# A change to a kernel

A Trainium2 kernel in raw Bass. Each change is traced through the code before it is run; then its result is given, and at the end why.

## The kernel

This version passes the check below.

~~~python
from contextlib import ExitStack
import concourse.bass as bass
from concourse import mybir
F32 = mybir.dt.float32
I32 = mybir.dt.int32
ALU = mybir.AluOpType
ACT = mybir.ActivationFunctionType
AX = mybir.AxisListType
BATCH, FIELDS, DIM = 512, 32, 16
HID = 64
P = 128
TILES = BATCH // P
TCOLS = DIM * P
CH = 512
PC = 2 * CH
KT = FIELDS * HID // P
GR = 4
UNIT = 2
UPJ = KT // UNIT
L0U = 2
DENSE = 16
HOT = ((18, 20, 22, 24), (19, 21, 23, 25), (0, 2), (17, 26), (1,))
HP, HOT_C = 125, 10
HOT_TABLES = [t for group in HOT for t in group]
COLD = [t for t in range(FIELDS) if t not in HOT_TABLES]
def hot_place(t):
    return 2 * DIM * (t % 8 // 2), t // 8, t % 2
assert all(len({hot_place(t)[0] for t in group}) == len(group) for group in HOT)
TOP1, TOP2 = 512, 256
M1, M2 = TOP1 // P, TOP2 // P
X0ROWS = FIELDS + DIM
MADE = 3
ZR = 4
PZR = 2
JOBS = ("L1a", "L0b", "L2a", "L1b", "L0c", "L2b")
POOL_UNITS = {"L1a": 2, "L2a": 2, "L1b": 2, "L2b": 2}
POOL_UNITS_LAST = {"L1a": 3, "L2a": 2, "L1b": 2, "L2b": 2}
POOL_AT = {0: (), 1: (5,), 2: (4, 7), 3: (3, 5, 7)}
GATHERS = {"L1a": 10, "L2a": 5, "L1b": 10, "L2b": 7}
GRANULES = {1: (0, 1, 2, 3), 2: (2, 3, 0, 1)}
def layer(job):
    return int(job[1])
class Counts:
    def __init__(self, last):
        self.last = last
        self.jobs = [j for j in JOBS if not (last and j == "L0c")]
        self.share = POOL_UNITS_LAST if last else POOL_UNITS
        self.dve, self.pool, self.mm, at, pat, mat = {}, {}, {}, 0, 0, 0
        self.dve_ends, self.pool_ends = [], []
        for j in self.jobs:
            self.dve[j], self.pool[j] = at, pat
            self.mm[j] = mat
            if layer(j) == 0:
                self.dve_ends += [mat + n + 1 for n in range(L0U)]
                mat += L0U + 1
            else:
                for pos in range(UPJ):
                    (self.pool_ends if pos in POOL_AT[self.share[j]] else self.dve_ends).append(mat + pos + 1)
                mat += UPJ
            at += L0U if layer(j) == 0 else UPJ - self.share[j]
            pat += self.share.get(j, 0)
        self.dve_units, self.pool_units, self.mm_units = at, pat, mat
    def pool_at(self, job):
        return POOL_AT[self.share[job]]
    def units(self, job):
        n = {True: 0, False: 0}
        for pos in range(UPJ):
            on_pool = pos in self.pool_at(job)
            yield pos, GRANULES[layer(job)][pos // 2], pos % 2, on_pool, n[on_pool]
            n[on_pool] += 1
    def job_number(self, job, i):
        return 6 * i + 2 + self.jobs.index(job)
    def dve_before(self, job, i):
        return L0U + i * BODY.dve_units + self.dve[job]
    def pool_before(self, job, i):
        return i * BODY.pool_units + self.pool[job]
    def used(self, job, i, granule):
        return self.mm_before(job, i) + 2 * GRANULES[layer(job)].index(granule) + 2
    def job_end(self, job, i):
        n = L0U if layer(job) == 0 else UPJ - self.share[job]
        return self.dve_before(job, i) + n, self.pool_before(job, i) + self.share.get(job, 0)
    def mm_before(self, job, i):
        return L0U + 1 + i * BODY.mm_units + self.mm[job]
    def mm_end(self, job, i):
        return self.mm_before(job, i) + (L0U + 1 if layer(job) == 0 else UPJ)
    def mm_when_free(self, job, n, on_pool, i):
        mine, before, ring = (self.pool_ends, BODY.pool_ends, PZR) if on_pool else (self.dve_ends, BODY.dve_ends, ZR)
        u = (self.pool if on_pool else self.dve)[job] + n - ring
        off = mine[u] if u >= 0 else max(before[u] - BODY.mm_units, -L0U)
        return L0U + 1 + i * BODY.mm_units + off
BODY, LAST = Counts(False), Counts(True)
assert BODY.dve_units % ZR == 0 and BODY.pool_units % PZR == 0
assert sum(GATHERS.values()) == FIELDS
def pair_of(job, i):
    return 2 * i + "abc".index(job[2])
def program(nc, dense_ctx, ids, tables, w_top1, b_top1, w_top2, b_top2, w_top3, w0, w1, w2, out):
    ctx = ExitStack()
    with ctx:
        def sb(name, shape, dt=F32):
            return ctx.enter_context(nc.sbuf_tensor(name, shape, dt))
        def sem(name):
            return ctx.enter_context(nc.semaphore(name))
        x0_dram = nc.dram_tensor("x0_dram", (TILES, X0ROWS, TCOLS), F32)
        w0_h2 = nc.dram_tensor("w0_h2", (FIELDS, 2 * FIELDS, HID), F32)
        w0_m2 = nc.dram_tensor("w0_m2", (X0ROWS, FIELDS, HID), F32)
        idx = sb("idx", [P, FIELDS], I32)
        idx1 = sb("idx1", [P, FIELDS], I32)
        emb = sb("emb", [P, FIELDS * DIM])
        dctx = sb("dctx", [P, DENSE])
        ident = sb("ident", [P, P])
        x0t = sb("x0t", [P, 4, P])
        rep = sb("rep", [P, PC])
        shf = sb("shf", [P, 4, PC])
        bc = sb("bc", [P, 6, GR, PC])
        z = sb("z", [P, ZR, UNIT, PC])
        pz = sb("pz", [P, PZR, UNIT, PC])
        z16 = sb("z16", [P, PC])
        xdup = sb("xdup", [P, 2, PC])
        xs = sb("xs", [P, 2, CH])
        zp = sb("zp", [P, 3, 2, P])
        zin = sb("zin", [P, 3, P])
        dense_t = sb("dense_t", [DENSE, P])
        h1 = sb("h1", [P, M1, P])
        h2 = sb("h2", [P, M2, P])
        yrow = sb("yrow", [1, P])
        w0s = sb("w0s", [P, 4, HID])
        w16s = sb("w16s", [P, HID])
        w0a = pz[:, 1, 0, 0:4 * HID].rearrange("p (t k) -> p t k", k=HID)
        w0b = pz[:, 1, 0, 4 * HID:8 * HID].rearrange("p (t k) -> p t k", k=HID)
        w16a = pz[0:DIM, 1, 0, 8 * HID:9 * HID]
        w16b = pz[0:DIM, 1, 0, 9 * HID:10 * HID]
        bc_flat = bc.rearrange("p s t c -> p (s t c)")
        used = 0
        def borrow(words):
            nonlocal used
            used += words
            assert used <= 6 * GR * PC
            return bc_flat[0:HP, used - words:used]
        ids_bc = borrow(P * FIELDS).bitcast(I32).rearrange("p (b t) -> p b t", t=FIELDS)
        row_no = borrow(2 * HOT_C).bitcast(I32).rearrange("p (k c) -> p k c", k=2)
        hot_c = {t: tables[t].shape[0] // HP for t in HOT_TABLES}
        assert all(tables[t].shape[0] == HP * c and c <= HOT_C for t, c in hot_c.items())
        hot_sizes = sorted(set(hot_c.values()))
        assert len(hot_sizes) <= 2
        hot_rows = {t: borrow(c * DIM).rearrange("p (c d) -> p c d", d=DIM) for t, c in hot_c.items()}
        odd_words = sum(c for t, c in hot_c.items() if t % 2) * 2 * DIM
        hot_odd = borrow(odd_words).rearrange("p (c d) -> p c d", d=2 * DIM)
        odd_at = {}
        for t in HOT_TABLES:
            if t % 2:
                odd_at[t] = sum(hot_c[u] for u in odd_at)
        onehot = {t: borrow(c * P).rearrange("p (c b) -> p c b", b=P) for t, c in hot_c.items()}
        x0r = borrow(PC)[0:FIELDS, :]
        pick = borrow(GR * P)[0:FIELDS, :]
        wl = sb("wl", [P, 2, KT, HID])
        wt1 = sb("wt1", [P, 3, TOP1])
        wt1d = sb("wt1d", [DENSE, TOP1])
        wt2 = sb("wt2", [P, M1, TOP2])
        wt3 = sb("wt3", [P, M2])
        bt1 = sb("bt1", [P, M1])
        bt2 = sb("bt2", [P, M2])
        y_ps = ctx.enter_context(nc.psum_tensor("y_ps", [P, 2, CH], F32))
        x_ps = ctx.enter_context(nc.psum_tensor("x_ps", [P, 2, PC], F32))
        t_ps = ctx.enter_context(nc.psum_tensor("t_ps", [P, 4, P], F32))
        m_ps = ctx.enter_context(nc.psum_tensor("m_ps", [P, 4, P], F32))
        hot_ps = [m_ps[:, :, :], y_ps[:, 1, :].rearrange("p (q b) -> p q b", b=P)]
        ids_loaded = sem("ids_loaded")
        ids1_loaded = sem("ids1_loaded")
        dctx_loaded = sem("dctx_loaded")
        ids_spread = sem("ids_spread")
        hot_loaded = [sem(f"hot_loaded{n}") for n in range(len(HOT))]
        hot_zeroed = sem("hot_zeroed")
        numbered = sem("numbered")
        onehot_made = sem("onehot_made")
        hot_mm = sem("hot_mm")
        hot_shifted = sem("hot_shifted")
        hot_summed = sem("hot_summed")
        gathered = sem("gathered")
        x0_transposed = sem("x0_transposed")
        x0t_ready = sem("x0t_ready")
        x0_stored = sem("x0_stored")
        l0_loaded = [sem(f"l0_loaded{n}") for n in range(L0U)]
        l0_first = [sem(f"l0_first{t}") for t in range(4)]
        x0r_loaded = sem("x0r_loaded")
        pick_ready = sem("pick_ready")
        repeated = sem("repeated")
        first_made = sem("first_made")
        bc_loaded = [sem(f"bc_loaded{n}") for n in range(6)]
        z_made = sem("z_made")
        z16_made = sem("z16_made")
        pz_made = sem("pz_made")
        x_ready = sem("x_ready")
        xdup_ready = sem("xdup_ready")
        xs_ready = sem("xs_ready")
        dsum_done = sem("dsum_done")
        zin_ready = sem("zin_ready")
        h1_mm = sem("h1_mm")
        h1_ready = sem("h1_ready")
        h2_mm = sem("h2_mm")
        h2_ready = sem("h2_ready")
        y_mm = sem("y_mm")
        contracted = sem("contracted")
        y_copied = sem("y_copied")
        y_stored = sem("y_stored")
        dense_transposed = sem("dense_transposed")
        dense_ready = sem("dense_ready")
        zeroed = sem("zeroed")
        ident_ready = sem("ident_ready")
        w0_copied = sem("w0_copied")
        w0_loaded = sem("w0_loaded")
        w0_summed = sem("w0_summed")
        w_loaded = sem("w_loaded")
        wt_loaded = sem("wt_loaded")
        def bc_slot(pair_parity, granule):
            return granule + (4 * pair_parity if granule < 2 else 0)
        def bc_count(job, i, granule):
            second = "abc".index(job[2])
            return 32 * (i + 1) if granule < 2 else 32 * (2 * i + second + 1)
        def parity(job):
            return "abc".index(job[2]) % 2
        made_inc = 32 // (2 * GR)
        zero_list = [zp[:], zin[:], z16[:], w16s[:]]
        block = ctx.enter_context(nc.Block())
        @block.sync
        def _(sp):
            def load_l0(base, loaded=[l0_loaded[t // UNIT] for t in range(4)]):
                sp.dma_start(rep[:, :], bass.AP(x0_dram, base, [[0, 4], [TCOLS, FIELDS], [1, PC]])).then_inc(loaded[0], 16)
                for t in range(4):
                    if t == UNIT:
                        sp.dma_start(z16[0:DIM, :], bass.AP(x0_dram, base + DIM * TCOLS, [[TCOLS, DIM], [1, PC]])).then_inc(loaded[t], 16)
                    sp.dma_start(shf[:, t, :], bass.AP(x0_dram, base + 4 * t * TCOLS,
                                                       [[TCOLS, 4], [TCOLS, FIELDS], [1, PC]])).then_inc(loaded[t], 16)
            def load_bc(base, half, granule):
                slot = bc_slot(half, granule)
                for j in range(2):
                    sp.dma_start(bc[HID * j:HID * (j + 1), slot, :, :],
                                 bass.AP(x0_dram, base + j * TCOLS if j else base, [[0, HID], [2 * TCOLS, GR], [1, PC]])).then_inc(bc_loaded[slot], 16)
            def start(tile, half, granule=0):
                return tile * (X0ROWS * TCOLS) + (half * PC + 2 * GR * granule * TCOLS)
            sp.dma_start(idx[:, :], ids[0:P, :]).then_inc(ids_loaded, 16)
            sp.dma_start(ids_bc, bass.AP(ids.tensor, 0, [[0, HP], [FIELDS, P], [1, FIELDS]])).then_inc(ids_spread, 16)
            for n, group in enumerate(HOT):
                for t in group:
                    sp.dma_start(hot_rows[t], tables[t].rearrange("(p c) d -> p c d", p=HP)).then_inc(hot_loaded[n], 16)
            sp.dma_start(idx1[:, :], ids[P:2 * P, :]).then_inc(ids1_loaded, 16)
            sp.dma_start(w0_h2[:, 0:FIELDS, :], w0).then_inc(w0_copied, 16)
            sp.dma_start(w0_h2[:, FIELDS:2 * FIELDS, :], w0).then_inc(w0_copied, 16)
            sp.dma_start(w0_m2[0:FIELDS, :, :], w0).then_inc(w0_copied, 16)
            sp.dma_start(w0_m2[FIELDS:X0ROWS, :, :], w0[0:DIM, :, :]).then_inc(w0_copied, 16)
            for n, w in enumerate((w1, w2)):
                for j in range(2):
                    sp.dma_start(wl[HID * j:HID * (j + 1), n, :, :],
                                 w.rearrange("(t j) h k -> j h t k", j=2)[j]).then_inc(w_loaded, 16)
            sp.wait_ge(w0_copied, 4 * 16)
            for j in range(4):
                rows = slice(FIELDS * j, FIELDS * (j + 1))
                sp.dma_start(w0a[rows, :, :], bass.AP(w0_h2, j * HID, [[(2 * FIELDS + 1) * HID, FIELDS], [4 * HID, 4], [1, HID]])).then_inc(w0_loaded, 16)
                sp.dma_start(w0b[rows, :, :], bass.AP(w0_m2, j * FIELDS * HID, [[(FIELDS + 1) * HID, FIELDS], [4 * FIELDS * HID, 4], [1, HID]])).then_inc(w0_loaded, 16)
            sp.dma_start(w16a, bass.AP(w0_h2, DIM * HID, [[(2 * FIELDS + 1) * HID, DIM], [1, HID]])).then_inc(w0_loaded, 16)
            sp.dma_start(w16b, bass.AP(w0_m2, DIM * FIELDS * HID, [[(FIELDS + 1) * HID, DIM], [1, HID]])).then_inc(w0_loaded, 16)
            for c in range(2):
                sp.dma_start(wt1[HID * c:HID * (c + 1), :, :], w_top1[0:3 * HID, :].rearrange("(l k) n -> k l n", l=3)).then_inc(wt_loaded, 16)
            sp.dma_start(wt1d[:, :], w_top1[3 * HID:3 * HID + DENSE, :]).then_inc(wt_loaded, 16)
            sp.dma_start(wt2[:, :, :], w_top2.rearrange("(t p) n -> p t n", p=P)).then_inc(wt_loaded, 16)
            with nc.allow_non_contiguous_dma(reason="a few hundred words, once"):
                sp.dma_start(wt3[:, :], w_top3.rearrange("(t p) o -> p (t o)", p=P)).then_inc(wt_loaded, 16)
                sp.dma_start(bt1[:, :], b_top1.rearrange("(t p) -> p t", p=P)).then_inc(wt_loaded, 16)
                sp.dma_start(bt2[:, :], b_top2.rearrange("(t p) -> p t", p=P)).then_inc(wt_loaded, 16)
            sp.wait_ge(x0_stored, 2 * 16)
            sp.wait_ge(zeroed, 1 + len(zero_list))
            sp.dma_start(x0r, bass.AP(x0_dram, 0, [[TCOLS, FIELDS], [1, PC]])).then_inc(x0r_loaded, 16)
            load_l0(start(0, 0), l0_first)
            for g in range(4):
                if g != MADE:
                    load_bc(start(0, 0, g), 0, g)
            def body(i, c):
                if not c.last:
                    sp.wait_ge(gathered, 16 * (len(COLD) + FIELDS * (i + 1)))
                    sp.dma_start(idx[:, :], ids[bass.ds((i + 2) % TILES * P, P), :]).then_inc(ids_loaded, 16)
                sp.wait_ge(contracted, c.mm_before("L1a", i))
                sp.dma_start(dctx[:, :], dense_ctx[bass.ds(i * P, P), :]).then_inc(dctx_loaded, 16)
                load_l0(start(i, 1))
                load_bc(start(i, 1, 0), 1, 0)
                load_bc(start(i, 1, 1), 1, 1)
                for g in (2, 3):
                    sp.wait_ge(contracted, c.used("L2a", i, g))
                    load_bc(start(i, 1, g), 1, g)
                if c.last:
                    return
                sp.wait_ge(x0_stored, 2 * 16 * (i + 2))
                load_l0(start(i + 1, 0))
                sp.wait_ge(contracted, c.mm_end("L2a", i))
                load_bc(start(i + 1, 0, 0), 0, 0)
                load_bc(start(i + 1, 0, 1), 0, 1)
                for g in (2, 3):
                    sp.wait_ge(contracted, c.used("L2b", i, g))
                    load_bc(start(i + 1, 0, g), 0, g)
            with sp.Fori(0, TILES - 1) as i:
                body(i, BODY)
            body(TILES - 1, LAST)
            sp.wait_ge(y_stored, 16 * (TILES + 1))
        @block.gpsimd
        def _(pool):
            pool.memset(ident[:, :], 0.0).then_inc(zeroed, 1)
            for t in zero_list:
                pool.memset(t, 0.0).then_inc(zeroed, 1)
            pool.memset(xs[:, 1, :], 0.0).then_inc(xs_ready, 1)
            pool.memset(dense_t[:, :], 0.0).then_inc(dense_ready, 1)
            pool.wait_ge(zeroed, 1)
            pool.affine_select(out=ident[:, :], in_=ident[:, :], compare_op=ALU.not_equal, fill=1.0,
                               base=0, pattern=[[-1, P]], channel_multiplier=1).then_inc(ident_ready, 1)
            for k, c in enumerate(hot_sizes):
                pool.iota(row_no[:, k, 0:c], pattern=[[1, c]], base=0, channel_multiplier=c).then_inc(numbered, 1)
            def gather(ts, idx=idx):
                for t in ts:
                    pool.indirect_dma_start(out=emb[:, DIM * t:DIM * (t + 1)], out_offset=None, in_=tables[t],
                                            in_offset=bass.IndirectOffsetOnAxis(ap=idx[:, t:t + 1], axis=0)).then_inc(gathered, 16)
            pool.wait_ge(hot_zeroed, 1)
            pool.wait_ge(ids_loaded, 16)
            gather(COLD)
            pool.wait_ge(ids1_loaded, 16)
            pool.wait_ge(x0_transposed, 1)
            gather(range(FIELDS), idx1)
            def body(i, c):
                got = 0
                for job in ("L1a", "L2a", "L1b", "L2b"):
                    src = layer(job) - 1
                    if c.share[job]:
                        pool.wait_ge(xdup_ready, 2 * pair_of(job, i) + src + 1)
                    for _, g, half, on_pool, n in c.units(job):
                        if not on_pool:
                            continue
                        slot = (c.pool[job] + n) % PZR
                        bslot = bc_slot(parity(job), g)
                        if job == "L1a" and n == 1 and not c.last:
                            pool.wait_ge(ids_loaded, 16 * (i + 2))
                            pool.wait_ge(x0_transposed, i + 2)
                        pool.wait_ge(bc_loaded[bslot], bc_count(job, i, g))
                        pool.wait_ge(contracted, c.mm_when_free(job, n, True, i))
                        pool.tensor_tensor(out=pz[:, slot, :, :],
                                           in0=xdup[:, src, None, :].broadcast_to([P, UNIT, PC]),
                                           in1=bc[:, bslot, UNIT * half:UNIT * (half + 1), :], op=ALU.mult).then_inc(pz_made, 1)
                    if not c.last:
                        with pool.If(i < TILES - 2):
                            gather(range(got, got + GATHERS[job]))
                        got += GATHERS[job]
            with pool.Fori(0, TILES - 1) as i:
                body(i, BODY)
            body(TILES - 1, LAST)
        @block.vector
        def _(dve):
            def l0_units(p, slot0, free):
                for n in range(L0U):
                    dve.wait_ge(l0_loaded[n], 3 * 16 * p)
                    dve.wait_ge(contracted, free[n])
                    dve.tensor_tensor(out=z[:, (slot0 + n) % ZR, :, :], in0=rep[:, None, :].broadcast_to([P, UNIT, PC]),
                                      in1=shf[:, UNIT * n:UNIT * (n + 1), :], op=ALU.mult).then_inc(z_made, 1)
                dve.tensor_tensor(out=z16[0:DIM, :], in0=rep[0:DIM, :], in1=z16[0:DIM, :], op=ALU.mult).then_inc(z16_made, 1)
            def dsum(number, par, lay, pr):
                dve.wait_ge(xs_ready, number + 1)
                dve.tensor_reduce(out=zp[:, lay, pr, :], in_=xs[:, par, :].rearrange("p (d b) -> p b d", b=P),
                                  op=ALU.add, axis=AX.X).then_inc(dsum_done, 1)
            def zadd(lay, number, mlps):
                dve.wait_ge(dsum_done, number + 1)
                if mlps is not None:
                    dve.wait_ge(h1_mm, mlps)
                dve.tensor_tensor(out=zin[:, lay, :], in0=zp[:, lay, 0, :], in1=zp[:, lay, 1, :], op=ALU.add).then_inc(zin_ready, 1)
            for area in (emb[:, :], hot_odd, hot_ps[0], hot_ps[1]):
                dve.memset(area, 0.0).then_inc(hot_zeroed, 1)
            dve.wait_ge(numbered, len(hot_sizes))
            dve.wait_ge(ids_spread, 16)
            for t in HOT_TABLES:
                k, c = hot_sizes.index(hot_c[t]), hot_c[t]
                dve.tensor_tensor(out=onehot[t], in0=ids_bc[:, None, :, t].broadcast_to([HP, c, P]),
                                  in1=row_no[:, k, 0:c, None].broadcast_to([HP, c, P]), op=ALU.is_equal).then_inc(onehot_made, 1)
            dve.wait_ge(zeroed, 1 + len(zero_list))
            dve.wait_ge(w0_loaded, 10 * 16)
            dve.tensor_copy(w0s[0:FIELDS, 0, :], w0a[0:FIELDS, 0, :]).then_inc(w0_summed, 1)
            dve.tensor_tensor(out=w0s[0:FIELDS, 1:4, :], in0=w0a[0:FIELDS, 1:4, :], in1=w0b[0:FIELDS, 1:4, :], op=ALU.add).then_inc(w0_summed, 1)
            for j in range(1, 4):
                rows = slice(FIELDS * j, FIELDS * (j + 1))
                dve.tensor_tensor(out=w0s[rows, :, :], in0=w0a[rows, :, :], in1=w0b[rows, :, :], op=ALU.add).then_inc(w0_summed, 1)
            dve.tensor_tensor(out=w16s[0:DIM, :], in0=w16a, in1=w16b, op=ALU.add).then_inc(w0_summed, 1)
            dve.wait_ge(ident_ready, 1)
            dve.tensor_copy(pick.rearrange("m (r n) -> m r n", n=HID),
                            ident[0:FIELDS, 2 * GR * MADE:2 * GR * (MADE + 1), None].broadcast_to([FIELDS, 2 * GR, HID])).then_inc(pick_ready, 1)
            dve.wait_ge(hot_mm, len(HOT))
            dve.tensor_copy(x0t[:, :, :], hot_ps[0]).then_inc(hot_summed, 1)
            dve.wait_ge(hot_summed, 1)
            dve.tensor_tensor(out=x0t[:, :, :], in0=x0t[:, :, :], in1=hot_ps[1], op=ALU.add).then_inc(hot_summed, 1)
            dve.wait_ge(hot_summed, 2)
            dve.wait_ge(x0_transposed, 1)
            dve.tensor_tensor(out=x0t[:, :, :], in0=x0t[:, :, :], in1=t_ps[:, :, :], op=ALU.add).then_inc(x0t_ready, 1)
            for t in range(4):
                dve.wait_ge(l0_first[t], 16 * (2 if t in (0, UNIT) else 1))
                if t == UNIT:
                    dve.tensor_tensor(out=z16[0:DIM, :], in0=rep[0:DIM, :], in1=z16[0:DIM, :], op=ALU.mult).then_inc(z16_made, 1)
                dve.tensor_tensor(out=z[:, t // UNIT, t % UNIT, :], in0=rep[:, :], in1=shf[:, t, :],
                                  op=ALU.mult).then_inc(z_made if t % UNIT else first_made, 1)
            dsum(1, 0, 0, 0)
            def body(i, c):
                def units(job, hooks):
                    if layer(job) == 0:
                        l0_units(pair_of(job, i), L0U + c.dve[job], [c.mm_when_free(job, n, False, i) for n in range(L0U)])
                        return
                    src = layer(job) - 1
                    dve.wait_ge(x_ready, 2 * pair_of(job, i) + src + 1)
                    for _, g, half, on_pool, n in c.units(job):
                        if on_pool:
                            continue
                        if n in hooks:
                            hooks[n]()
                        bslot = bc_slot(parity(job), g)
                        dve.wait_ge(bc_loaded[bslot], bc_count(job, i, g))
                        dve.wait_ge(contracted, c.mm_when_free(job, n, False, i))
                        dve.tensor_tensor(out=z[:, (L0U + c.dve[job] + n) % ZR, :, :],
                                          in0=x_ps[:, src, None, :].broadcast_to([P, UNIT, PC]),
                                          in1=bc[:, bslot, UNIT * half:UNIT * (half + 1), :], op=ALU.mult).then_inc(z_made, 1)
                def sums(job, lay, pr, mlps=None):
                    def run():
                        number = c.job_number(job, i)
                        dsum(number, c.jobs.index(job) % 2, lay, pr)
                        if mlps is not None:
                            zadd(lay, number, mlps)
                    return run
                def sums_before():
                    dsum(6 * i + 1, 1, 2, 1)
                    zadd(2, 6 * i + 1, None)
                units("L1a", {3: sums_before})
                units("L0b", {})
                units("L2a", {2: sums("L1a", 1, 0), 5: sums("L0b", 0, 1, i + 1)})
                units("L1b", {3: sums("L2a", 2, 0)})
                if not c.last:
                    units("L0c", {})
                    units("L2b", {2: sums("L1b", 1, 1, i + 1), 5: sums("L0c", 0, 0)})
                else:
                    units("L2b", {3: sums("L1b", 1, 1, i + 1)})
                    sums("L2b", 2, 1, i + 1)()
            with dve.Fori(0, TILES - 1) as i:
                body(i, BODY)
            body(TILES - 1, LAST)
        @block.scalar
        def _(act):
            def spread(bank, src):
                for dst, done in ((x_ps, x_ready), (xdup, xdup_ready)):
                    for c in range(2):
                        for half in range(2):
                            op = act.activation(dst[HID * half:HID * (half + 1), src, CH * c:CH * (c + 1)],
                                                y_ps[HID * c:HID * (c + 1), bank, :], ACT.Relu)
                    op.then_inc(done, 1)
            def keep(bank, par):
                act.activation(xs[:, par, :], y_ps[:, bank, :], ACT.Relu).then_inc(xs_ready, 1)
            def copy_x0(tile):
                act.wait_ge(x0_transposed, tile + 1)
                act.activation(x0t[:, :, :], t_ps[:, :, :], ACT.Copy).then_inc(x0t_ready, 1)
            def store_x0(tile):
                act.wait_ge(x0t_ready, tile + 1)
                for row, quarters in ((0, 4), (FIELDS, 2)):
                    dst = bass.AP(x0_dram, tile * (X0ROWS * TCOLS) + row * TCOLS, [[P, P], [8 * TCOLS, quarters], [1, P]])
                    act.dma_start(dst, x0t[:, 0:quarters, :]).then_inc(x0_stored, 16)
            def evac(i, c, job):
                number = c.job_number(job, i)
                par = c.jobs.index(job) % 2
                act.wait_ge(contracted, c.mm_end(job, i))
                if layer(job) < 2:
                    spread(par, layer(job))
                act.wait_ge(dsum_done, number - 1)
                keep(par, par)
            def top1(n):
                act.wait_ge(h1_mm, n + 1)
                for m in range(M1):
                    op = act.activation(h1[:, m, :], m_ps[:, m, :], ACT.Relu, bias=bt1[:, m:m + 1])
                op.then_inc(h1_ready, 1)
            def top2(n):
                act.wait_ge(h2_mm, n + 1)
                for m in range(M2):
                    op = act.activation(h2[:, m, :], m_ps[:, m, :], ACT.Relu, bias=bt2[:, m:m + 1])
                op.then_inc(h2_ready, 1)
            def top3(n, block_row):
                act.wait_ge(y_mm, n + 1)
                act.activation(yrow[:, :], m_ps[0:1, 0, :], ACT.Copy).then_inc(y_copied, 1)
                act.wait_ge(y_copied, n + 1)
                act.dma_start(out[bass.ds(block_row * P, P), :].rearrange("b o -> o b"), yrow[:, :]).then_inc(y_stored, 16)
            act.wait_ge(hot_zeroed, 2)
            for n, group in enumerate(HOT):
                act.wait_ge(hot_loaded[n], 16 * len(group))
                for t in group:
                    if t % 2:
                        act.activation(hot_odd[:, odd_at[t]:odd_at[t] + hot_c[t], DIM:2 * DIM], hot_rows[t], ACT.Copy).then_inc(hot_shifted, 1)
            store_x0(0)
            act.wait_ge(zeroed, 1 + len(zero_list))
            act.wait_ge(wt_loaded, 7 * 16)
            for h in range(2 * GR):
                act.wait_ge(repeated, h + 1)
                act.activation(bc[:, bc_slot(0, MADE), h // 2, CH * (h % 2):CH * (h % 2 + 1)], x_ps[:, 1, CH * (h % 2):CH * (h % 2 + 1)],
                               ACT.Copy).then_inc(bc_loaded[bc_slot(0, MADE)], made_inc)
            act.wait_ge(contracted, L0U + 1)
            keep(0, 0)
            spread(0, 0)
            def body(i, c):
                if not c.last:
                    act.wait_ge(x0_stored, 2 * 16 * (i + 1))
                    copy_x0(i + 1)
                    store_x0(i + 1)
                evac(i, c, "L1a")
                top1(i)
                evac(i, c, "L0b")
                top2(i)
                evac(i, c, "L2a")
                top3(i, (i + TILES - 1) % TILES)
                act.wait_ge(dense_transposed, i + 1)
                act.wait_ge(h1_mm, i + 1)
                act.activation(dense_t[:, :], m_ps[0:DENSE, 1, :], ACT.Copy).then_inc(dense_ready, 1)
                evac(i, c, "L1b")
                if not c.last:
                    evac(i, c, "L0c")
                evac(i, c, "L2b")
                act.wait_ge(y_stored, 16 * (i + 1))
            with act.Fori(0, TILES - 1) as i:
                body(i, BODY)
            body(TILES - 1, LAST)
            top1(TILES)
            top2(TILES)
            top3(TILES, TILES - 1)
        @block.tensor
        def _(pe):
            def tile_mms(bank, weights, products, start, stop):
                for c in range(2):
                    op = pe.matmul(y_ps[HID * c:HID * (c + 1), bank, :], weights, products[:, CH * c:CH * (c + 1)],
                                   start=start, stop=stop)
                return op
            def l0_job(first, p, slot0, bank):
                for n in range(L0U):
                    pe.wait_ge(z_made, first + n + 1)
                    for t in range(UNIT):
                        op = tile_mms(bank, w0s[:, UNIT * n + t, :], z[:, (slot0 + n) % ZR, t, :], n == 0 and t == 0, False)
                    op.then_inc(contracted, 1)
                pe.wait_ge(z16_made, p + 1)
                tile_mms(bank, w16s[:, :], z16[:, :], False, True).then_inc(contracted, 1)
            def transposes(tile):
                pe.wait_ge(gathered, 16 * (len(COLD) + FIELDS * tile))
                pe.wait_ge(x0t_ready, tile)
                for q in range(4):
                    op = pe.transpose(t_ps[:, q, :], emb[:, P * q:P * (q + 1)], ident[:, :])
                op.then_inc(x0_transposed, 1)
            pe.wait_ge(hot_zeroed, 4)
            done = odd = 0
            for n, group in enumerate(HOT):
                done += len(group)
                odd += sum(t % 2 for t in group)
                pe.wait_ge(hot_loaded[n], 16 * len(group))
                if odd:
                    pe.wait_ge(hot_shifted, odd)
                pe.wait_ge(onehot_made, done)
                for c in range(HOT_C):
                    for t in group:
                        if c < hot_c[t]:
                            row, q, upper = hot_place(t)
                            rows = hot_odd[:, odd_at[t] + c, :] if upper else hot_rows[t][:, c, :]
                            width = 2 * DIM if upper else DIM
                            op = pe.matmul(hot_ps[upper][row:row + width, q, :], rows, onehot[t][:, c, :], start=c == 0, stop=c == hot_c[t] - 1)
                op.then_inc(hot_mm, 1)
            pe.wait_ge(ident_ready, 1)
            pe.wait_ge(zeroed, 1 + len(zero_list))
            transposes(0)
            pe.wait_ge(w0_summed, 6)
            pe.wait_ge(w_loaded, 4 * 16)
            pe.wait_ge(pick_ready, 1)
            pe.wait_ge(x0r_loaded, 16)
            for h in range(2 * GR):
                if h >= 2:
                    pe.wait_ge(bc_loaded[bc_slot(0, MADE)], (h - 1) * made_inc)
                cols = slice(CH * (h % 2), CH * (h % 2 + 1))
                pe.matmul(x_ps[:, 1, cols], pick[:, P * (h // 2):P * (h // 2 + 1)], x0r[:, cols], start=True, stop=True).then_inc(repeated, 1)
            for t in range(4):
                pe.wait_ge(z_made if t % UNIT else first_made, t // UNIT + 1)
                if t == UNIT:
                    pe.wait_ge(z16_made, 1)
                    tile_mms(0, w16s[:, :], z16[:, :], False, False).then_inc(contracted, 1)
                op = tile_mms(0, w0s[:, t, :], z[:, t // UNIT, t % UNIT, :], t == 0, t == 3)
                if t % UNIT:
                    op.then_inc(contracted, 1)
            pe.wait_ge(wt_loaded, 7 * 16)
            pe.wait_ge(xdup_ready, 1)
            def mlp1_begin(n):
                pe.wait_ge(zin_ready, 3 * n)
                pe.wait_ge(dense_ready, n + 1)
                for m in range(M1):
                    cols = slice(P * m, P * (m + 1))
                    pe.matmul(m_ps[:, m, :], wt1d[:, cols], dense_t[:, :], start=m == 0, stop=False, skip_group_check=True)
                    for lay in range(2):
                        pe.matmul(m_ps[:, m, :], wt1[:, lay, cols], zin[:, lay, :], start=False, stop=False, skip_group_check=True)
            def mlp1_end(n):
                pe.wait_ge(zin_ready, 3 * n + 1)
                for m in range(M1):
                    op = pe.matmul(m_ps[:, m, :], wt1[:, 2, P * m:P * (m + 1)], zin[:, 2, :], start=False, stop=True, skip_group_check=True)
                op.then_inc(h1_mm, 1)
            def mlp1(n):
                pe.wait_ge(zin_ready, 3 * n + 1)
                pe.wait_ge(dense_ready, n + 1)
                for m in range(M1):
                    cols = slice(P * m, P * (m + 1))
                    for lay in range(3):
                        pe.matmul(m_ps[:, m, :], wt1[:, lay, cols], zin[:, lay, :], start=lay == 0, stop=False)
                    op = pe.matmul(m_ps[:, m, :], wt1d[:, cols], dense_t[:, :], start=False, stop=True)
                op.then_inc(h1_mm, 1)
            def mlp2(n):
                pe.wait_ge(h1_ready, n + 1)
                for m in range(M2):
                    for t in range(M1):
                        op = pe.matmul(m_ps[:, m, :], wt2[:, t, P * m:P * (m + 1)], h1[:, t, :], start=t == 0, stop=t == M1 - 1)
                op.then_inc(h2_mm, 1)
            def mlp3(n):
                pe.wait_ge(h2_ready, n + 1)
                for t in range(M2):
                    op = pe.matmul(m_ps[0:1, 0, :], wt3[:, t:t + 1], h2[:, t, :], start=t == 0, stop=t == M2 - 1)
                op.then_inc(y_mm, 1)
            def dense(i):
                pe.wait_ge(dctx_loaded, 16 * (i + 1))
                pe.wait_ge(y_copied, i + 1)
                pe.transpose(m_ps[0:DENSE, 1, :], dctx[:, :], ident[:, :]).then_inc(dense_transposed, 1)
            def body(i, c):
                def job(name, middle=None, at=4):
                    number = c.job_number(name, i)
                    bank = c.jobs.index(name) % 2
                    pe.wait_ge(xs_ready, number - 1)
                    if layer(name) == 0:
                        l0_job(c.dve_before(name, i), pair_of(name, i), L0U + c.dve[name], bank)
                        return
                    for pos, g, half, on_pool, n in c.units(name):
                        if pos == at and middle:
                            middle()
                        if on_pool:
                            pe.wait_ge(pz_made, c.pool_before(name, i) + n + 1)
                            src = pz[:, (c.pool[name] + n) % PZR, :, :]
                        else:
                            pe.wait_ge(z_made, c.dve_before(name, i) + n + 1)
                            src = z[:, (L0U + c.dve[name] + n) % ZR, :, :]
                        for t in range(UNIT):
                            op = tile_mms(bank, wl[:, layer(name) - 1, GR * g + UNIT * half + t, :], src[:, t, :],
                                          pos == 0 and t == 0, pos == UPJ - 1 and t == UNIT - 1)
                        op.then_inc(contracted, 1)
                job("L1a", middle=None if c.last else lambda: transposes(i + 1))
                mlp1(i)
                job("L0b")
                mlp2(i)
                job("L2a")
                mlp3(i)
                job("L1b", middle=lambda: dense(i))
                if not c.last:
                    job("L0c")
                job("L2b", middle=(lambda: mlp1_begin(TILES)) if c.last else None, at=UPJ - 1)
            with pe.Fori(0, TILES - 1) as i:
                body(i, BODY)
            body(TILES - 1, LAST)
            mlp1_end(TILES)
            mlp2(TILES)
            mlp3(TILES)
def kernel(**inputs):
    import numpy as np
    import concourse.bacc as bacc
    from concourse.bass_utils import run_bass_kernel_spmd
    nc = bacc.Bacc("TRN2", target_bir_lowering=False, num_devices=1, dynamic_dma_scratch_size=8192)
    arrays, args = {}, {}
    for name, value in inputs.items():
        a = np.ascontiguousarray(value)
        arrays[f"in_{name}"] = a
        args[name] = nc.dram_tensor(f"in_{name}", a.shape, mybir.dt.from_np(a.dtype), kind="ExternalInput").ap()
    out = nc.dram_tensor("out_0", (BATCH, 1), F32, kind="ExternalOutput").ap()
    program(nc, args["dense_ctx"], args["ids"], [args[f"tbl_{t}"] for t in range(FIELDS)],
            args["W_top1"], args["b_top1"], args["W_top2"], args["b_top2"], args["W_top3"],
            args["L0_rec_W0"], args["L0_rec_W1"], args["L0_rec_W2"], out)
    return run_bass_kernel_spmd(nc, [arrays], core_ids=[0]).results[0]["out_0"]
~~~

## The check

Each version is built for the chip and then run in the instruction-level simulator with its race detector on. The run must end, and the outputs must be finite and agree with the reference within bounds. A version can fail by a data race, a semaphore race, a deadlock, NaN or inf, wrong values, a read of memory that it has not written, or a refusal by the build. The simulator fills memory that was never written with NaN and refuses most reads of bytes that still belong to an earlier tile.

## Change 1, to the kernel above

~~~diff
--- before.py
+++ after.py
@@ -29,14 +29,17 @@
 TOP1, TOP2 = 512, 256
 M1, M2 = TOP1 // P, TOP2 // P
 X0ROWS = FIELDS + DIM
-MADE = 3
+MADE = 2
+TRANSPOSE_AT = 6
 ZR = 4
 PZR = 2
 JOBS = ("L1a", "L0b", "L2a", "L1b", "L0c", "L2b")
 POOL_UNITS = {"L1a": 2, "L2a": 2, "L1b": 2, "L2b": 2}
 POOL_UNITS_LAST = {"L1a": 3, "L2a": 2, "L1b": 2, "L2b": 2}
 POOL_AT = {0: (), 1: (5,), 2: (4, 7), 3: (3, 5, 7)}
-GATHERS = {"L1a": 10, "L2a": 5, "L1b": 10, "L2b": 7}
+FIRST = 16
+BETWEEN = 0
+GATHERS = {"L1a": range(FIRST, FIELDS), "L2a": range(0), "L1b": range(0, 10), "L2b": range(10, FIRST)}
 GRANULES = {1: (0, 1, 2, 3), 2: (2, 3, 0, 1)}
 def layer(job):
     return int(job[1])
@@ -90,7 +93,7 @@
         return L0U + 1 + i * BODY.mm_units + off
 BODY, LAST = Counts(False), Counts(True)
 assert BODY.dve_units % ZR == 0 and BODY.pool_units % PZR == 0
-assert sum(GATHERS.values()) == FIELDS
+assert sorted(t for ts in GATHERS.values() for t in ts) == list(range(FIELDS))
 def pair_of(job, i):
     return 2 * i + "abc".index(job[2])
 def program(nc, dense_ctx, ids, tables, w_top1, b_top1, w_top2, b_top2, w_top3, w0, w1, w2, out):
@@ -103,8 +106,8 @@
         x0_dram = nc.dram_tensor("x0_dram", (TILES, X0ROWS, TCOLS), F32)
         w0_h2 = nc.dram_tensor("w0_h2", (FIELDS, 2 * FIELDS, HID), F32)
         w0_m2 = nc.dram_tensor("w0_m2", (X0ROWS, FIELDS, HID), F32)
+        idx0 = sb("idx0", [P, FIELDS], I32)
         idx = sb("idx", [P, FIELDS], I32)
-        idx1 = sb("idx1", [P, FIELDS], I32)
         emb = sb("emb", [P, FIELDS * DIM])
         dctx = sb("dctx", [P, DENSE])
         ident = sb("ident", [P, P])
@@ -150,8 +153,9 @@
             if t % 2:
                 odd_at[t] = sum(hot_c[u] for u in odd_at)
         onehot = {t: borrow(c * P).rearrange("p (c b) -> p c b", b=P) for t, c in hot_c.items()}
-        x0r = borrow(PC)[0:FIELDS, :]
-        pick = borrow(GR * P)[0:FIELDS, :]
+        used += GR * P
+        assert used <= 6 * GR * PC
+        pick = bc_flat[:, used - GR * P:used]
         wl = sb("wl", [P, 2, KT, HID])
         wt1 = sb("wt1", [P, 3, TOP1])
         wt1d = sb("wt1d", [DENSE, TOP1])
@@ -165,6 +169,7 @@
         m_ps = ctx.enter_context(nc.psum_tensor("m_ps", [P, 4, P], F32))
         hot_ps = [m_ps[:, :, :], y_ps[:, 1, :].rearrange("p (q b) -> p q b", b=P)]
         ids_loaded = sem("ids_loaded")
+        ids0_loaded = sem("ids0_loaded")
         ids1_loaded = sem("ids1_loaded")
         dctx_loaded = sem("dctx_loaded")
         ids_spread = sem("ids_spread")
@@ -181,7 +186,7 @@
         x0_stored = sem("x0_stored")
         l0_loaded = [sem(f"l0_loaded{n}") for n in range(L0U)]
         l0_first = [sem(f"l0_first{t}") for t in range(4)]
-        x0r_loaded = sem("x0r_loaded")
+        rep_loaded = sem("rep_loaded")
         pick_ready = sem("pick_ready")
         repeated = sem("repeated")
         first_made = sem("first_made")
@@ -223,8 +228,8 @@
         block = ctx.enter_context(nc.Block())
         @block.sync
         def _(sp):
-            def load_l0(base, loaded=[l0_loaded[t // UNIT] for t in range(4)]):
-                sp.dma_start(rep[:, :], bass.AP(x0_dram, base, [[0, 4], [TCOLS, FIELDS], [1, PC]])).then_inc(loaded[0], 16)
+            def load_l0(base, loaded=[l0_loaded[t // UNIT] for t in range(4)], rep_loaded=l0_loaded[0]):
+                sp.dma_start(rep[:, :], bass.AP(x0_dram, base, [[0, 4], [TCOLS, FIELDS], [1, PC]])).then_inc(rep_loaded, 16)
                 for t in range(4):
                     if t == UNIT:
                         sp.dma_start(z16[0:DIM, :], bass.AP(x0_dram, base + DIM * TCOLS, [[TCOLS, DIM], [1, PC]])).then_inc(loaded[t], 16)
@@ -237,12 +242,12 @@
                                  bass.AP(x0_dram, base + j * TCOLS if j else base, [[0, HID], [2 * TCOLS, GR], [1, PC]])).then_inc(bc_loaded[slot], 16)
             def start(tile, half, granule=0):
                 return tile * (X0ROWS * TCOLS) + (half * PC + 2 * GR * granule * TCOLS)
-            sp.dma_start(idx[:, :], ids[0:P, :]).then_inc(ids_loaded, 16)
+            sp.dma_start(idx0[:, :], ids[0:P, :]).then_inc(ids0_loaded, 16)
             sp.dma_start(ids_bc, bass.AP(ids.tensor, 0, [[0, HP], [FIELDS, P], [1, FIELDS]])).then_inc(ids_spread, 16)
             for n, group in enumerate(HOT):
                 for t in group:
                     sp.dma_start(hot_rows[t], tables[t].rearrange("(p c) d -> p c d", p=HP)).then_inc(hot_loaded[n], 16)
-            sp.dma_start(idx1[:, :], ids[P:2 * P, :]).then_inc(ids1_loaded, 16)
+            sp.dma_start(idx[:, :], ids[P:2 * P, :]).then_inc(ids1_loaded, 16)
             sp.dma_start(w0_h2[:, 0:FIELDS, :], w0).then_inc(w0_copied, 16)
             sp.dma_start(w0_h2[:, FIELDS:2 * FIELDS, :], w0).then_inc(w0_copied, 16)
             sp.dma_start(w0_m2[0:FIELDS, :, :], w0).then_inc(w0_copied, 16)
@@ -268,20 +273,20 @@
                 sp.dma_start(bt2[:, :], b_top2.rearrange("(t p) -> p t", p=P)).then_inc(wt_loaded, 16)
             sp.wait_ge(x0_stored, 2 * 16)
             sp.wait_ge(zeroed, 1 + len(zero_list))
-            sp.dma_start(x0r, bass.AP(x0_dram, 0, [[TCOLS, FIELDS], [1, PC]])).then_inc(x0r_loaded, 16)
-            load_l0(start(0, 0), l0_first)
+            load_l0(start(0, 0), l0_first, rep_loaded)
             for g in range(4):
                 if g != MADE:
                     load_bc(start(0, 0, g), 0, g)
+            sp.wait_ge(repeated, 2 * GR)
             def body(i, c):
-                if not c.last:
-                    sp.wait_ge(gathered, 16 * (len(COLD) + FIELDS * (i + 1)))
-                    sp.dma_start(idx[:, :], ids[bass.ds((i + 2) % TILES * P, P), :]).then_inc(ids_loaded, 16)
                 sp.wait_ge(contracted, c.mm_before("L1a", i))
                 sp.dma_start(dctx[:, :], dense_ctx[bass.ds(i * P, P), :]).then_inc(dctx_loaded, 16)
                 load_l0(start(i, 1))
                 load_bc(start(i, 1, 0), 1, 0)
                 load_bc(start(i, 1, 1), 1, 1)
+                if not c.last:
+                    sp.wait_ge(gathered, 16 * (len(COLD) + FIELDS * (i + 1)))
+                    sp.dma_start(idx[:, :], ids[bass.ds((i + 2) % TILES * P, P), :]).then_inc(ids_loaded, 16)
                 for g in (2, 3):
                     sp.wait_ge(contracted, c.used("L2a", i, g))
                     load_bc(start(i, 1, g), 1, g)
@@ -316,13 +321,12 @@
                     pool.indirect_dma_start(out=emb[:, DIM * t:DIM * (t + 1)], out_offset=None, in_=tables[t],
                                             in_offset=bass.IndirectOffsetOnAxis(ap=idx[:, t:t + 1], axis=0)).then_inc(gathered, 16)
             pool.wait_ge(hot_zeroed, 1)
-            pool.wait_ge(ids_loaded, 16)
-            gather(COLD)
+            pool.wait_ge(ids0_loaded, 16)
+            gather(COLD, idx0)
             pool.wait_ge(ids1_loaded, 16)
             pool.wait_ge(x0_transposed, 1)
-            gather(range(FIELDS), idx1)
+            gather(range(FIRST))
             def body(i, c):
-                got = 0
                 for job in ("L1a", "L2a", "L1b", "L2b"):
                     src = layer(job) - 1
                     if c.share[job]:
@@ -332,18 +336,24 @@
                             continue
                         slot = (c.pool[job] + n) % PZR
                         bslot = bc_slot(parity(job), g)
-                        if job == "L1a" and n == 1 and not c.last:
-                            pool.wait_ge(ids_loaded, 16 * (i + 2))
-                            pool.wait_ge(x0_transposed, i + 2)
+                        if n == 1 and not c.last:
+                            if job == "L1b":
+                                pool.wait_ge(ids_loaded, 16 * (i + 1))
+                                pool.wait_ge(x0_transposed, i + 2)
                         pool.wait_ge(bc_loaded[bslot], bc_count(job, i, g))
                         pool.wait_ge(contracted, c.mm_when_free(job, n, True, i))
                         pool.tensor_tensor(out=pz[:, slot, :, :],
                                            in0=xdup[:, src, None, :].broadcast_to([P, UNIT, PC]),
                                            in1=bc[:, bslot, UNIT * half:UNIT * (half + 1), :], op=ALU.mult).then_inc(pz_made, 1)
-                    if not c.last:
+                        if n == 0 and job == "L1a" and not c.last:
+                            gather(GATHERS[job][:BETWEEN])
+                    if c.last:
+                        continue
+                    if job[2] == "a":
+                        gather(GATHERS[job][BETWEEN if job == "L1a" else 0:])
+                    else:
                         with pool.If(i < TILES - 2):
-                            gather(range(got, got + GATHERS[job]))
-                        got += GATHERS[job]
+                            gather(GATHERS[job])
             with pool.Fori(0, TILES - 1) as i:
                 body(i, BODY)
             body(TILES - 1, LAST)
@@ -382,7 +392,9 @@
                 dve.tensor_tensor(out=w0s[rows, :, :], in0=w0a[rows, :, :], in1=w0b[rows, :, :], op=ALU.add).then_inc(w0_summed, 1)
             dve.tensor_tensor(out=w16s[0:DIM, :], in0=w16a, in1=w16b, op=ALU.add).then_inc(w0_summed, 1)
             dve.wait_ge(ident_ready, 1)
-            dve.tensor_copy(pick.rearrange("m (r n) -> m r n", n=HID),
+            dve.memset(pick, 0.0).then_inc(pick_ready, 1)
+            dve.wait_ge(pick_ready, 1)
+            dve.tensor_copy(pick[0:FIELDS, :].rearrange("m (r n) -> m r n", n=HID),
                             ident[0:FIELDS, 2 * GR * MADE:2 * GR * (MADE + 1), None].broadcast_to([FIELDS, 2 * GR, HID])).then_inc(pick_ready, 1)
             dve.wait_ge(hot_mm, len(HOT))
             dve.tensor_copy(x0t[:, :, :], hot_ps[0]).then_inc(hot_summed, 1)
@@ -391,8 +403,9 @@
             dve.wait_ge(hot_summed, 2)
             dve.wait_ge(x0_transposed, 1)
             dve.tensor_tensor(out=x0t[:, :, :], in0=x0t[:, :, :], in1=t_ps[:, :, :], op=ALU.add).then_inc(x0t_ready, 1)
+            dve.wait_ge(rep_loaded, 16)
             for t in range(4):
-                dve.wait_ge(l0_first[t], 16 * (2 if t in (0, UNIT) else 1))
+                dve.wait_ge(l0_first[t], 16 * (2 if t == UNIT else 1))
                 if t == UNIT:
                     dve.tensor_tensor(out=z16[0:DIM, :], in0=rep[0:DIM, :], in1=z16[0:DIM, :], op=ALU.mult).then_inc(z16_made, 1)
                 dve.tensor_tensor(out=z[:, t // UNIT, t % UNIT, :], in0=rep[:, :], in1=shf[:, t, :],
@@ -490,22 +503,26 @@
             store_x0(0)
             act.wait_ge(zeroed, 1 + len(zero_list))
             act.wait_ge(wt_loaded, 7 * 16)
-            for h in range(2 * GR):
+            def keep_repeat(h):
                 act.wait_ge(repeated, h + 1)
-                act.activation(bc[:, bc_slot(0, MADE), h // 2, CH * (h % 2):CH * (h % 2 + 1)], x_ps[:, 1, CH * (h % 2):CH * (h % 2 + 1)],
-                               ACT.Copy).then_inc(bc_loaded[bc_slot(0, MADE)], made_inc)
+                cols = slice(CH * (h % 2), CH * (h % 2 + 1))
+                act.activation(bc[:, bc_slot(0, MADE), h // 2, cols], x_ps[:, 1, cols], ACT.Copy).then_inc(bc_loaded[bc_slot(0, MADE)], made_inc)
+            for h in range(6):
+                keep_repeat(h)
             act.wait_ge(contracted, L0U + 1)
             keep(0, 0)
             spread(0, 0)
+            for h in (6, 7):
+                keep_repeat(h)
             def body(i, c):
+                evac(i, c, "L1a")
+                top1(i)
+                evac(i, c, "L0b")
+                top2(i)
                 if not c.last:
                     act.wait_ge(x0_stored, 2 * 16 * (i + 1))
                     copy_x0(i + 1)
                     store_x0(i + 1)
-                evac(i, c, "L1a")
-                top1(i)
-                evac(i, c, "L0b")
-                top2(i)
                 evac(i, c, "L2a")
                 top3(i, (i + TILES - 1) % TILES)
                 act.wait_ge(dense_transposed, i + 1)
@@ -529,6 +546,9 @@
                     op = pe.matmul(y_ps[HID * c:HID * (c + 1), bank, :], weights, products[:, CH * c:CH * (c + 1)],
                                    start=start, stop=stop)
                 return op
+            def keep_warm(n):
+                for _ in range(n):
+                    pe.matmul(x_ps[:, 0, 0:CH], ident[:, :], zp[:, 0:2, :, :], start=True, stop=True)
             def l0_job(first, p, slot0, bank):
                 for n in range(L0U):
                     pe.wait_ge(z_made, first + n + 1)
@@ -543,6 +563,8 @@
                 for q in range(4):
                     op = pe.transpose(t_ps[:, q, :], emb[:, P * q:P * (q + 1)], ident[:, :])
                 op.then_inc(x0_transposed, 1)
+            pe.wait_ge(ident_ready, 1)
+            pe.wait_ge(zeroed, 1 + len(zero_list))
             pe.wait_ge(hot_zeroed, 4)
             done = odd = 0
             for n, group in enumerate(HOT):
@@ -560,26 +582,35 @@
                             width = 2 * DIM if upper else DIM
                             op = pe.matmul(hot_ps[upper][row:row + width, q, :], rows, onehot[t][:, c, :], start=c == 0, stop=c == hot_c[t] - 1)
                 op.then_inc(hot_mm, 1)
-            pe.wait_ge(ident_ready, 1)
-            pe.wait_ge(zeroed, 1 + len(zero_list))
             transposes(0)
+            keep_warm(9)
             pe.wait_ge(w0_summed, 6)
             pe.wait_ge(w_loaded, 4 * 16)
-            pe.wait_ge(pick_ready, 1)
-            pe.wait_ge(x0r_loaded, 16)
-            for h in range(2 * GR):
+            def repeat(h):
                 if h >= 2:
                     pe.wait_ge(bc_loaded[bc_slot(0, MADE)], (h - 1) * made_inc)
                 cols = slice(CH * (h % 2), CH * (h % 2 + 1))
-                pe.matmul(x_ps[:, 1, cols], pick[:, P * (h // 2):P * (h // 2 + 1)], x0r[:, cols], start=True, stop=True).then_inc(repeated, 1)
-            for t in range(4):
+                pe.matmul(x_ps[:, 1, cols], pick[:, P * (h // 2):P * (h // 2 + 1)], rep[:, cols], start=True, stop=True).then_inc(repeated, 1)
+            def l0_first_tile(t):
                 pe.wait_ge(z_made if t % UNIT else first_made, t // UNIT + 1)
-                if t == UNIT:
-                    pe.wait_ge(z16_made, 1)
-                    tile_mms(0, w16s[:, :], z16[:, :], False, False).then_inc(contracted, 1)
                 op = tile_mms(0, w0s[:, t, :], z[:, t // UNIT, t % UNIT, :], t == 0, t == 3)
                 if t % UNIT:
                     op.then_inc(contracted, 1)
+            pe.wait_ge(pick_ready, 2)
+            pe.wait_ge(rep_loaded, 16)
+            for h in range(3):
+                repeat(h)
+            l0_first_tile(0)
+            repeat(3)
+            repeat(4)
+            l0_first_tile(1)
+            repeat(5)
+            pe.wait_ge(z16_made, 1)
+            tile_mms(0, w16s[:, :], z16[:, :], False, False).then_inc(contracted, 1)
+            l0_first_tile(2)
+            l0_first_tile(3)
+            repeat(6)
+            repeat(7)
             pe.wait_ge(wt_loaded, 7 * 16)
             pe.wait_ge(xdup_ready, 1)
             def mlp1_begin(n):
@@ -640,11 +671,11 @@
                             op = tile_mms(bank, wl[:, layer(name) - 1, GR * g + UNIT * half + t, :], src[:, t, :],
                                           pos == 0 and t == 0, pos == UPJ - 1 and t == UNIT - 1)
                         op.then_inc(contracted, 1)
-                job("L1a", middle=None if c.last else lambda: transposes(i + 1))
+                job("L1a")
                 mlp1(i)
                 job("L0b")
                 mlp2(i)
-                job("L2a")
+                job("L2a", middle=None if c.last else lambda: transposes(i + 1), at=TRANSPOSE_AT)
                 mlp3(i)
                 job("L1b", middle=lambda: dense(i))
                 if not c.last:
~~~

### Trace

1. The diff in order.
- Constants: `MADE` 3→2, `TRANSPOSE_AT = 6`, `FIRST = 16`, `BETWEEN = 0`; `GATHERS` holds ranges.
- SBUF: `idx1` goes, `idx0` comes. `x0r` goes. `pick` becomes `[128, 512]` inside `bc_flat`.
- Semaphores: `ids0_loaded` and `rep_loaded` added, `x0r_loaded` removed.
- SP: `rep` signals `rep_loaded` on the first load, a wait on `repeated` precedes the loop, and the `idx` reload moves later.
- Pool: tile 0 uses `idx0`; fields 0–15 of the next tile are gathered an iteration early, 16–31 in L1a.
- DVE: zeroes `pick`, then fills it, and waits on `rep_loaded`.
- ACT: six copies into `bc`, then `keep`/`spread`, then two more; the `x0` copy moves behind `top2`.
- PE: two waits move up, `keep_warm(9)` is added, repeats interleave with the first layer 0, and transposes move to L2a position 6.

2. `MADE = 2`. `bc_slot(0, 2)` is slot 2. SP loads slots 0, 1 and 3, and ACT fills slot 2. `made_inc` is 32/8 = 4, so eight copies give 32, and `bc_count` for L1a, i=0, granule 2 is 32. The fill takes `ident[0:32, 16:24]`, fields 16–23. Column block t of `pick` holds fields 16+2t and 17+2t, 64 columns each, which is the layout `load_bc` gives. The count and the mapping agree.

3. Does `pick` sit in a slot that is loaded while PE reads it? Slots are 4096 words. The start is 4116 + 144S + 32So, with S the sum of `hot_c` and So its odd part. Table sizes are not printed. Slots 4 and 5 are loaded only in the body, after `sp.wait_ge(repeated, 2 * GR)`, so a `pick` there is safe. With every c = 8, S = 104 and So = 48, giving 20628, slot 5. Slot 3, now loaded early, would need a start below 16384, an average c under about 6. The printed lines do not settle that, but 13 tables with c up to 10 point to slot 4 or 5. It remains a small uncertainty.

4. Are `pick` rows 32–127 defined? `dve.memset(pick, 0.0).then_inc(pick_ready, 1)` covers all 128 partitions. DVE waits for 1, fills rows 0–31, and PE waits for 2. `rep` fills all 128 partitions with four copies of 32 fields, so the extra rows contribute exact zeros. PE waits for `rep_loaded` 16, and only the one first `rep` load increments it.

5. `load_l0` counts. The first time `l0_first[0]` gets 16 and `l0_first[2]` gets 32 (z16 and shf); DVE waits 32 only at t == 2. Later loads default to `rep_loaded=l0_loaded[0]`, so each `l0_loaded` rises by 48, as `3 * 16 * p` asks. PE's late `repeat(6)` and `repeat(7)` read `rep` after layer 0; SP's overwrite waits for `repeated` 8. Closed.

6. Prologue deadlock? PE runs repeats 0–2, tile 0, repeats 3 and 4, tile 1 (`contracted` 1), repeat 5, z16 (2), tiles 2 and 3 (3), repeats 6 and 7. Repeat h waits for (h−1)·4: 4 for h=2, 20 for h=6, 24 for h=7. ACT's h=0..5 need `repeated` 1..6, all issued before tile 2. ACT then waits `contracted` 3, spreads, and does h=6, 7. Values 20 and 24 come from copies 4 and 5. No cycle. `x_ps[:, 1]` occupies two banks and `x_ps[:, 0]` two others, so the spread, DVE's reads of src 0 and repeats 6, 7 never share a bank. Each repeat rewrites a bank only after its earlier copy finished.

7. `keep_warm`. It reads `ident` (after `ident_ready`) and `zp[:, 0:2, :, :]`, 2·2·128 = 512 columns zeroed before `zeroed` 5. It writes one 512-word bank, legal in size. DVE's first `zp` write waits `xs_ready` 2, from ACT's `keep` after `contracted` 3, and the Trainium skill's TensorE page says matmuls complete in program order. The same chain orders ACT's spread into that bank. The moving operand has three free dims against one in the output; the counts match at 512.

8. The open accumulation in `y_ps` bank 0 is interleaved with repeats. The Trainium skill's PSUM page says `first_mm` clears one bank × quadrants; repeats start groups in other banks. Column halves write different 64-partition ranges. Sums stay intact.

9. Gathers, in DMA counts. Prologue: 19 cold, then 16. i=0 L1a: 16, total 19+32. L1b and L2b: 10+6 for tile 2. i=1: total 19+64 after L1a. i=2: 16 more give 19+96, then the `If` is false because 2 < 2 fails. These totals equal those in `transposes(1..3)` and in SP's wait. Ranges cover each field once per tile.

10. Is `idx` or `emb` overwritten early? SP reloads `idx` after all gathers of tile i+1 land, and Pool waits `ids_loaded` 16(i+1) in L1b before using it; the loop load is that semaphore's only source. L1b also waits `x0_transposed` i+2 before writing `emb`. L1a gathers of i=0 follow `x0_transposed` 1, and those of i≥1 follow the previous L1b wait. L1b has two pool units, so n == 1 always occurs. No gather passes either full-count wait early.

11. Steady-state deadlock? SP's `gathered` wait needs Pool's L1a units, granules 2 and 3, slots 2 and 3, supplied earlier; L1a gathers need nothing SP issues later. ACT blocks in `copy_x0(i+1)` until PE reaches L2a position 6. PE's positions 0–5 need DVE and Pool units whose `x_ready` and `xdup_ready` came from L1a. DVE's hook at n=5 is position 6 and needs L0b's `keep`, already done. SP's waits for `used` L2a end at position 3 or 1, then `x0_stored` follows ACT's store. L0c comes two jobs later. No cycle.

12. `x0t` and `t_ps`: the copy waits for the previous stores, `2 * 16 * (i + 1)`, and the transposes wait `x0t_ready` i+1. SP's next `load_l0` follows `used("L2a", i, 3)`, which is past L0b's products, so `rep`, `shf` and `z16` are free.

13. Weighing. No fault is established. The riskiest new access is PE's late `rep` read, closed by `sp.wait_ge(repeated, 2 * GR)`. The remaining doubts are the unseen table sizes behind `pick`'s slot and the operand shape in `keep_warm`. The forecast is a pass.

Verdict before the run: it passes the check (chance of passing: 86 in 100).

### Result

The version passed the check.

## Why change 1 passed

A near version failed with a data race:

~~~text
RaceCondition: Single-core race (core 0)
WRITE(rep) without proper synchronization with prior op READ(rep) which is PE instruction #144, but this WRITE is only synchronized with PE instructions through #143. The current op is SDMA packets on HWDGE queue of SP (qSPDynamicHW) engines 0,1,2,3 (#55 on engine 0).
Prior Instruction I-1485 :  PE Matmult wait:S[bc_loaded3]>=20 out=[dt.float32@x_ps_set+1024:[[2048, 128], [1, 512]]] in=[dt.float32@rep_set:[[1024, 128], [1, 512]], dt.float32@bc_set+22516:[[24576, 128], [1, 128]]] start_tensor_calc=True stop_tensor_calc=True tile_size=(128, 128) tile_position=(0, 0)  update:S[repeated]++1
[cut]
~~~

From that version to this one (the hunks that bear on the fault; 12 others are left out):

~~~diff
--- before.py
+++ after.py
@@ -274,8 +278,6 @@
                 if g != MADE:
                     load_bc(start(0, 0, g), 0, g)
+            sp.wait_ge(repeated, 2 * GR)
             def body(i, c):
-                if not c.last:
-                    sp.wait_ge(gathered, 16 * (len(COLD) + FIELDS * (i + 1)))
-                    sp.dma_start(idx[:, :], ids[bass.ds((i + 2) % TILES * P, P), :]).then_inc(ids_loaded, 16)
                 sp.wait_ge(contracted, c.mm_before("L1a", i))
                 sp.dma_start(dctx[:, :], dense_ctx[bass.ds(i * P, P), :]).then_inc(dctx_loaded, 16)
~~~

The place most easily broken is the first body trip's reload of `rep`. Change 1 makes PE read `rep` directly in `repeat(h)`, and issues `repeat(6)` and `repeat(7)` after `l0_first_tile(3)`. That tile brings `contracted` to 3, which is all `sp.wait_ge(contracted, c.mm_before("L1a", i))` asks at i = 0, so this wait covers no later matmul.

The near version's prior instruction waits for `bc_loaded3` ≥ 20. Since (h − 1)·4 = 20 gives h = 6, it is `repeat(6)`. It reads `rep` and raises `repeated`; the SP write was synchronized only through PE #143. The differing line that answers this is `sp.wait_ge(repeated, 2 * GR)`. Eight increments, one per repeat, must arrive before `load_l0(start(i, 1))` can write `rep`, so #144 and `repeat(7)` are both covered.

The old kernel was protected twice: its repeats read `x0r`, a separate region, and all eight stood before layer 0 on PE.

The rule comes from the message: a DMA write over what a matmul reads needs synchronization that covers that earlier read, not only the PE instruction before it. The same hunk also takes the `idx` reload from the head of the body, which does not touch this pair; the 12 other hunks are not printed, and `bc_loaded3` suggests that `MADE` was still 3 there. No run isolates the added wait by itself.

On a chip. No chip run of this version is shown, and a pass in the simulator leaves that open.

The trace in hindsight. Step 5 decided it: "SP's overwrite waits for `repeated` 8" names the same reader, writer and line that the near version's race turns on, and step 13 ranks it as the riskiest access. Step 3 rested on table sizes that are not printed. The message helps there: the stationary operand sits at `bc_set+22516`, and for h = 6 that is 384 words into `pick`, so `pick` starts at 22132, inside slot 5 (20480 to 24575), if its placement is the same, as the printed hunks leave it. The same wait therefore also protects `pick` from body loads into slot 5. The pass settles the doubt about the three-dimensional moving operand in `keep_warm` for the build and simulator only.

To carry over. When matmuls that read a DMA-filled buffer are moved behind the instruction whose count releases that buffer's next load, check that the loading queue waits for a count that covers those late matmuls too, such as one they raise themselves.
